# Half-wise start-up projections for the first tile, DRAM token turn for the third tile, and a finer tail for the last tile

A Trainium2 kernel in raw Bass, reviewed for correctness before it was run.

## The reference

~~~python
import numpy as np
import jax
import jax.numpy as jnp
def _softmax(x, axis=-1):
    return jax.nn.softmax(x, axis=axis)
def _gelu(x):
    return jax.nn.gelu(x, approximate=True)
def _silu(x):
    return jax.nn.silu(x)
def _sigmoid(x):
    return jax.nn.sigmoid(x)
def _layernorm(x, axis=-1, eps=1e-05):
    m = jnp.mean(x, axis=axis, keepdims=True)
    v = jnp.var(x, axis=axis, keepdims=True)
    return (x - m) / jnp.sqrt(v + eps)
def _scatter_add(tgt, idx, src, axis=0):
    return tgt.at[idx].add(src)
def _segment_sum(src, seg, n):
    return jax.ops.segment_sum(src, seg, n)
kernel_name = 'mk_sandwich_d1_jaxref_r8_631e5f'
def setup_inputs(seed: int=0):
    np.random.seed(seed)
    _w = jnp.asarray
    def _L0_attn_setup():
        import jax, jax.numpy as jnp
        import numpy as np
        B, N, E, HD = (4, 256, 256, 128)
        E2 = 2 * E
        EPS = 1e-06
        key = jax.random.key(seed)
        ks = jax.random.split(key, 7)
        s = 0.02
        return {'x': jax.random.normal(ks[0], (B, N, E), dtype=jnp.float32), 'Wq1': jax.random.normal(ks[1], (E, HD), dtype=jnp.float32) * s, 'Wq2': jax.random.normal(ks[2], (HD, E2), dtype=jnp.float32) * s, 'Wk1': jax.random.normal(ks[3], (E, HD), dtype=jnp.float32) * s, 'Wk2': jax.random.normal(ks[4], (HD, E2), dtype=jnp.float32) * s, 'Wv': jax.random.normal(ks[5], (E, E2), dtype=jnp.float32) * s, 'Wo': jax.random.normal(ks[6], (E2, E), dtype=jnp.float32) * s, 'norm_w': jnp.ones((E2,), dtype=jnp.float32)}
    _L0_attn_in = _L0_attn_setup()
    def _L0_ffn_setup():
        import jax, jax.numpy as jnp
        import numpy as np
        N_BLOCKS = 6
        DIM = 256
        HIDDEN = 4 * DIM
        LN_EPS = 1e-05
        W_SCALE = 0.02
        def _block(x, w1, b1, w2, b2):
            h = jax.nn.gelu(jnp.einsum('bsd,hd->bsh', x, w1) + b1, approximate=False)
            return jnp.einsum('bsh,dh->bsd', h, w2) + b2 + x
        def _layernorm(x, g, b):
            mu = jnp.mean(x, axis=-1, keepdims=True)
            var = jnp.mean(jnp.square(x - mu), axis=-1, keepdims=True)
            return (x - mu) * jax.lax.rsqrt(var + LN_EPS) * g + b
        key = jax.random.key(seed)
        ks = jax.random.split(key, 4)
        x = jax.random.normal(ks[0], (4, 256, DIM), dtype=jnp.float32)
        W1 = jax.random.normal(ks[1], (N_BLOCKS, HIDDEN, DIM), dtype=jnp.float32) * W_SCALE
        B1 = jnp.zeros((N_BLOCKS, HIDDEN), dtype=jnp.float32)
        W2 = jax.random.normal(ks[2], (N_BLOCKS, DIM, HIDDEN), dtype=jnp.float32) * W_SCALE
        B2 = jnp.zeros((N_BLOCKS, DIM), dtype=jnp.float32)
        LN_G = jnp.ones((N_BLOCKS - 1, DIM), dtype=jnp.float32)
        LN_B = jnp.zeros((N_BLOCKS - 1, DIM), dtype=jnp.float32)
        return {'x': x, 'W1': W1, 'B1': B1, 'W2': W2, 'B2': B2, 'LN_G': LN_G, 'LN_B': LN_B}
    _L0_ffn_in = _L0_ffn_setup()
    _d = {'L0_attn_x': _L0_attn_in['x'], 'L0_attn_Wq1': _L0_attn_in['Wq1'], 'L0_attn_Wq2': _L0_attn_in['Wq2'], 'L0_attn_Wk1': _L0_attn_in['Wk1'], 'L0_attn_Wk2': _L0_attn_in['Wk2'], 'L0_attn_Wv': _L0_attn_in['Wv'], 'L0_attn_Wo': _L0_attn_in['Wo'], 'L0_attn_norm_w': _L0_attn_in['norm_w'], 'L0_ffn_W1': _L0_ffn_in['W1'], 'L0_ffn_B1': _L0_ffn_in['B1'], 'L0_ffn_W2': _L0_ffn_in['W2'], 'L0_ffn_B2': _L0_ffn_in['B2'], 'L0_ffn_LN_G': _L0_ffn_in['LN_G'], 'L0_ffn_LN_B': _L0_ffn_in['LN_B']}
    _x0 = _d['L0_attn_x']
    _d['L0_attn_x'] = jax.random.normal(jax.random.fold_in(jax.random.key(seed), 1), (4, 512, 256), dtype=_x0.dtype)
    del _x0
    return _d
def reference(L0_attn_x, L0_attn_Wq1, L0_attn_Wq2, L0_attn_Wk1, L0_attn_Wk2, L0_attn_Wv, L0_attn_Wo, L0_attn_norm_w, L0_ffn_W1, L0_ffn_B1, L0_ffn_W2, L0_ffn_B2, L0_ffn_LN_G, L0_ffn_LN_B):
    def _L0_attn_ref(x, Wq1, Wq2, Wk1, Wk2, Wv, Wo, norm_w):
        import jax, jax.numpy as jnp
        import numpy as np
        B, N, E, HD = (4, 256, 256, 128)
        E2 = 2 * E
        EPS = 1e-06
        q = jax.nn.silu(x @ Wq1 @ Wq2)
        log_f_raw = x @ Wk1 @ Wk2
        v = x @ Wv
        f = jax.nn.sigmoid(log_f_raw)
        log_f = jax.nn.log_sigmoid(f)
        a = jnp.exp(log_f)
        k = 1.0 - a
        def combine(c1, c2):
            a1, b1 = c1
            a2, b2 = c2
            return (a1 * a2, a2 * b1 + b2)
        _, h = jax.lax.associative_scan(combine, (a, k * v), axis=1)
        out = q * h
        out = out * jax.lax.rsqrt(jnp.mean(out * out, axis=-1, keepdims=True) + EPS)
        out = out * norm_w
        return out @ Wo
    def _L0_ffn_ref(x, W1, B1, W2, B2, LN_G, LN_B):
        import jax, jax.numpy as jnp
        import numpy as np
        N_BLOCKS = 6
        DIM = 256
        HIDDEN = 4 * DIM
        LN_EPS = 1e-05
        W_SCALE = 0.02
        def _block(x, w1, b1, w2, b2):
            h = jax.nn.gelu(jnp.einsum('bsd,hd->bsh', x, w1) + b1, approximate=False)
            return jnp.einsum('bsh,dh->bsd', h, w2) + b2 + x
        def _layernorm(x, g, b):
            mu = jnp.mean(x, axis=-1, keepdims=True)
            var = jnp.mean(jnp.square(x - mu), axis=-1, keepdims=True)
            return (x - mu) * jax.lax.rsqrt(var + LN_EPS) * g + b
        for i in range(N_BLOCKS):
            x = _block(x, W1[i], B1[i], W2[i], B2[i])
            if i < N_BLOCKS - 1:
                x = _layernorm(x, LN_G[i], LN_B[i])
        return x
    x = L0_attn_x
    x = x + _layernorm(_L0_attn_ref(_layernorm(x, axis=-1), L0_attn_Wq1, L0_attn_Wq2, L0_attn_Wk1, L0_attn_Wk2, L0_attn_Wv, L0_attn_Wo, L0_attn_norm_w), axis=-1)
    x = x + _layernorm(_L0_ffn_ref(_layernorm(x, axis=-1), L0_ffn_W1, L0_ffn_B1, L0_ffn_W2, L0_ffn_B2, L0_ffn_LN_G, L0_ffn_LN_B), axis=-1)
    return x
_drawn_inputs = setup_inputs
def setup_inputs(seed=0):
    import zlib
    import numpy as np
    out = dict(_drawn_inputs(seed))
    spreads = {'L0_attn_norm_w': (1.0, 0.2),
     'L0_ffn_B1': (0.0, 0.1),
     'L0_ffn_B2': (0.0, 0.1),
     'L0_ffn_LN_G': (1.0, 0.2),
     'L0_ffn_LN_B': (0.0, 0.1)}
    factors = {'L0_attn_Wk1': 6.352, 'L0_attn_Wk2': 6.374}
    for name, (base, spread) in spreads.items():
        noise = np.random.default_rng([zlib.crc32(name.encode()), seed]).standard_normal(out[name].shape)
        drawn = base * np.exp(spread * noise) if base else spread * noise
        out[name] = jnp.asarray(drawn.astype(out[name].dtype))
    for name, factor in factors.items():
        out[name] = (out[name] * factor).astype(out[name].dtype)
    return out
~~~

## The kernel before

This version passed the check below.

Parts that the change does not touch are left out, as marked.

~~~python
import numpy as np
import concourse.bass as bass
from concourse import mybir
from contextlib import ExitStack
NT = 4
NB = 6
SPIN = 15
TAIL = 2
TOK = 512
TAIL = 2
LAG = 3
RING = 4
EARLY = 2
XR = 4
HR = 4
SR = 2
EPS_LN = 1e-5
EPS_RMS = 1e-6
A_AT = [0.0, 20.4, 55.5, 91.9]
A_LONG = [22.0, 31.5, 43.7, 43.1]
F_AT = 50.01
W_AT = 10.46
F_MIX = 5.97
F_STEP = 2.62
LASTS = {"sync": 0.45, "scalar": 0.62, "vector": 0.68, "gpsimd": 1.3, "tensor": 1.52,
         "_st": 0.41, "_mv": 0.16, "_nm": 0.6, "_rs": 1.05, "_ve": 0.22, "_ng": 0.22, "_nb": 0.22, "ms": 0.16,
         "turn": 0.6, "turned": 0.6, "zk": 0.84, "zq": 0.84, "rms": 0.6, "proj": 1.6, "ua": 1.07, "u": 0.62,
         "t1": 0.6, "t2": 0.72, "a": 0.73, "scan": 1.28, "olo": 0.8, "o": 0.68, "ssum": 1.36,
         "f_rs": 0.75, "f_nm": 0.41, "x1": 0.8, "ghi": 0.7, "gf": 0.66,
         "wp_hi": 1.06, "wv_hi": 1.06, "wo_hi": 1.06, "wq1_hi": 0.42, "wk1_hi": 0.42,
         "wp_lo": 1.45, "wq2_lo": 1.45, "wk2_lo": 1.45, "wv_lo": 2.4, "wo_lo": 2.4, "wq1_lo": 0.42, "wk1_lo": 0.8,
         "wo_scaled": 1.9, "wo_sum": 1.15, "wo_mean": 0.16, "bias": 0.23, "nw": 0.22,
         "sum1": 1.45, "sum2": 1.45, "mu": 0.27, "va": 0.27, "vae": 0.16, "rsd": 2.92, "nn": 0.74, "y": 0.74,
         "ft": 0.38, "pre": 0.4, "end": 1.6, "fin0": 0.41, "fin1": 0.75,
         "mhalf": 0.1, "quarter": 0.1, "half": 0.1, "one": 0.06, "warm": 2.9, "idle_in": 0.53, "spin": 5.7}
FREE = {"sync": 0.0, "scalar": 0.11, "vector": 0.09, "gpsimd": 0.05, "tensor": 0.16}
HOP = 0.07
LAND = 2.1
RATE = 2.4e5
def arrange(queues, ring_free, slot_free, moved):
    todo = {e: sorted(q, key=lambda o: (o[0], o[1])) for e, q in queues.items()}
    order = {e: [] for e in queues}
    clock = {e: 0.0 for e in queues}
    ends, issued = {}, set()
    banks, bank_of, prior = [None] * (RING + EARLY), {}, {}
    shut = set()
    slots, slot_of = [None] * XR, {}
    wire = 0.0
    def kept(who):
        if who[0] != "mm1":
            return shut
        last = who[1] == 4 * NB - 1
        return shut | set(range(RING - 2 if last else RING, RING + EARLY))
    def lasts(e, done):
        if done is None:
# ... lines 56 to 152 left out
def sandwich(nc, x, wq1, wk1, wq2, wk2, wv, wo, nw, w1, b1, w2, b2, lng, lnb, ident_in, out):
    f32 = mybir.dt.float32
    f32r = mybir.dt.float32r
    ALU = mybir.AluOpType
    ACT = mybir.ActivationFunctionType
    ctx = ExitStack()
    with ctx:
        def sb(name, shape, dt=f32):
            return ctx.enter_context(nc.sbuf_tensor(name, shape, dt))
        X = sb("X", [128, NT, 4, 256])
        R = sb("R", [128, NT, 4, 256])
        XH = sb("XH", [128, XR, 2, TOK], f32r)
        XL = sb("XL", [128, XR, 2, TOK], f32r)
        WH = sb("WH", [128, 2, 4096], f32r)
        WL = sb("WL", [128, 2, 4096], f32r)
        STG = sb("STG", [128, SR, 1024])
        HH = sb("HH", [128, HR, TOK], f32r)
        HL = sb("HL", [128, HR, TOK], f32r)
        BS = sb("BS", [128, NB * 2])
        LG = sb("LG", [128, NB * 2 - 2])
        LB = sb("LB", [128, NB * 2 - 2])
        SA = sb("SA", [128, TOK])
        TB = sb("TB", [128, TOK])
        MB = sb("MB", [128, 2, TOK])
# ... lines 177 to 180 left out
        MU = sb("MU", [128, 16])
        VS = sb("VS", [128, 16])
        VN = sb("VN", [128, 16])
        RN = sb("RN", [128, 16])
        FB = sb("FB", [128, TOK])
        AB = sb("AB", [128, 2, TOK])
        KB = sb("KB", [128, 2, TOK])
        QB = sb("QB", [128, 4, TOK])
        SB = sb("SB", [128, 4, TOK])
        UH = sb("UH", [128, 2, TOK], f32r)
        UL = sb("UL", [128, 2, TOK], f32r)
        OH = sb("OH", [128, 2, TOK], f32r)
        OL = sb("OL", [128, 2, TOK], f32r)
        B1 = sb("B1", [128, NB * 8])
        NW = sb("NW", [128, 4])
        ID = sb("ID", [128, 128])
        ONE = sb("ONE", [128, 1])
        WARM = sb("WARM", [128, 1])
        QU = sb("QU", [128, 1])
        MH = sb("MH", [128, 16])
        ST = sb("ST", [128, NT, 4, 6])
        MV = sb("MV", [128, NT, 4, 2])
        VE = sb("VE", [128, NT, 4])
        RS = sb("RS", [128, NT, 4])
        MS = sb("MS", [128, NT, 4])
        NM = sb("NM", [128, NT, 4])
        NBS = sb("NBS", [128, NT, 4])
        HALF = sb("HALF", [128, 1])
        BK = [ctx.enter_context(nc.psum_tensor(f"BK{i}", [128, TOK], f32)) for i in range(8)]
        PA = [BK[6], BK[7]]
        ACC = [[BK[4], BK[5]], [BK[6], BK[7]]]
        TURNS = nc.dram_tensor("turns", (3, TOK, 256), f32, kind="Internal").ap()
        SUMS = nc.dram_tensor("sums", (4 * NB, 2, 128, 16), f32, kind="Internal").ap()
        queues = {e: [] for e in ("sync", "scalar", "vector", "gpsimd", "tensor")}
        sems, place = {}, {}
        ring_free, slot_free = {}, {}
        bank_of, slot_of, moved = {}, {}, {}
        def op(engine, key, waits, emit, done=None, step=1):
            queues[engine].append((key, len(queues[engine]), waits, emit, done, step))
        def product(key, waits, emit, done, freed):
            ring_free[done] = freed
            op("tensor", key, [*waits, ("ring", done)], lambda e: emit(e, bank_of[done]), done)
        def load(key, dst, src, name, waits=(), engine="sync"):
            moved[name] = 4 * int(np.prod(dst.shape))
            op(engine, key, waits, lambda e: e.dma_start(dst, src), name, 16)
        AW = {"q1": 0, "k1": 256, "q2": 512, "k2": 1024, "v": 1536, "o": 2560}
        raw = {"q1": R[:, 3, 0, :], "k1": R[:, 3, 1, :],
               "q2": R[:, 3, 2:4, :].rearrange("p a n -> p (a n)"),
               "k2": R[:, 2, 0:2, :].rearrange("p a n -> p (a n)"),
               "v": R[:, 1, :, :].rearrange("p a n -> p (a n)"),
               "o": STG[:, 0, :]}
        size = {"q1": 256, "k1": 256, "q2": 512, "k2": 512, "v": 1024, "o": 1024}
        srcs = {"q1": wq1, "k1": wk1, "q2": wq2, "k2": wk2, "v": wv, "o": wo}
        for c in range(4):
            load(-100 + c, X[:, 0, c, :], x[0][:, c, :], (f"ldx0{c}",),
                 engine="sync" if c % 2 == 0 else "scalar")
        for w, key in (("q1", -97), ("k1", -96), ("q2", -93), ("k2", -92), ("v", -91)):
            load(key, raw[w], srcs[w], ("ldw_" + w,))
        load(-95, ID[:, :], ident_in, ("ldid",))
        for t in range(1, NT):
            load(-80 + t, X[:, t, :, :], x[t], (f"ldx{t}",))
        load(-85, NW[:, :], nw, ("ldnw",))
        load(-84, raw["o"], srcs["o"], ("ldw_o",))
        load(-70, B1[:, :], b1, ("ldb1",))
        load(-69, BS[:, :], b2, ("ldb2",))
        load(-68, LG[:, :], lng, ("ldlg",))
        load(-67, LB[:, :], lnb, ("ldlb",))
        op("vector", -100, [], lambda e: e.memset(ONE[:, :], 1.0), ("one",))
        op("gpsimd", -100, [], lambda e: e.memset(MH[:, :], -0.5), ("mhalf",))
        op("gpsimd", -99, [], lambda e: e.memset(QU[:, :], 0.25), ("quarter",))
        op("gpsimd", -98.9, [], lambda e: e.memset(HALF[:, :], 0.5), ("half",))
        op("gpsimd", -4, [("ldnw",)], lambda e: e.tensor_scalar(NW[:, :], NW[:, :], -1.0, 1.0, ALU.mult, ALU.mult), ("nw",))
        op("gpsimd", -98, [], lambda e: e.memset(OH[:, 0, :].bitcast(f32), 1.0), ("idle_in",))
        def spin(e):
            for i in range(SPIN):
                r = e.matmul(PA[1][:, :], OH[:, 0, 0:128], OH[:, 0, :], start=True, stop=True)
            return r
        op("tensor", -100, [("idle_in",)], spin, ("spin",))
        op("scalar", -96.5, [("one",)], lambda e: e.activation(WARM[:, :], ONE[:, :], ACT.Gelu), ("warm",))
        def split(key, src, hi, lo, name, ready, hi_waits=(), lo_waits=(), lo_engine="gpsimd"):
            op("scalar", key, [*ready, *hi_waits],
               lambda e: e.activation(hi, src, ACT.Copy), (name + "_hi",))
            op(lo_engine, key + 0.5, [(name + "_hi",), *ready, *lo_waits],
               lambda e: e.tensor_tensor(lo, src, hi.bitcast(f32), ALU.subtract), (name + "_lo",))
        for w, key in (("q1", -60), ("k1", -59), ("q2", -12.6), ("k2", -12.4), ("v", -12.2)):
            a, early = AW[w], w in ("q1", "k1")
            split(key, raw[w], WH[:, 1, a:a + size[w]], WL[:, 1, a:a + size[w]], "w" + w, [("ldw_" + w,)],
                  hi_waits=[("after", ("xhi", "l1", 0, 1))] if w == "v" else [],
                  lo_waits=[("f_nm", c) for c in range(4)], lo_engine="vector" if early else "gpsimd")
        op("gpsimd", -2, [("ldw_o",), ("nw",)],
           lambda e: e.tensor_tensor(STG[:, 0, :].rearrange("p (m n) -> p m n", m=4),
                                     STG[:, 0, :].rearrange("p (m n) -> p m n", m=4),
                                     NW[:, :].unsqueeze(2).to_broadcast([128, 4, 256]), ALU.mult),
           ("wo_scaled",))
        split(0.5, raw["o"], WH[:, 1, 2560:3584], WL[:, 1, 2560:3584], "wo", [("wo_scaled",)])
        def piece(p):
            b, i = (p - 1) // 4, (p - 1) % 4
            src = (w1 if i < 2 else w2)[b][:, (i % 2) * 1024:(i % 2) * 1024 + 1024]
            return b, i, src, 1024 * i
        for p in range(1, 1 + 4 * NB):
            b, i, src, a = piece(p)
            if b == 0:
# ... lines 283 to 308 left out
        op("gpsimd", 5.0, [("ldb2",), ("ldlb",)],
           lambda e: e.tensor_tensor(BS[:, 2:], BS[:, 2:], LB[:, :], ALU.add), ("bias",))
        def feat(t, k):
            return R[:, t, :, k * 128:(k + 1) * 128]
        def by_chunk(ap):
            return ap.rearrange("p (c m) -> p c m", c=4)
        def stats(key, name, t, src, ready, gap=0.0):
# ... lines 316 to 334 left out
            op("gpsimd", key + gap * 4 + 0.7, [(name + "_rs", t), (name + "_ng", t)],
               lambda e: e.tensor_tensor(NBS[:, t, :], NM[:, t, :], RS[:, t, :], ALU.mult), (name + "_nb", t))
        def norm(key, name, t, dst, src, gap=0.0, extra=()):
            for c in range(4):
                op("scalar", key + gap * c, [(name + "_nb", t), (name + "_rs", t), *extra],
# ... lines 340 to 342 left out
        def first_norm(K, src, ready):
            for c in range(4):
                op("vector", K + 0.4 * c, ready(c), lambda e, c=c: e.bn_stats(ST[:, 0, c, :], src(c)), ("f_st", c))
                op("vector", K + 0.4 * c + 0.2, [("f_st", c)],
                   lambda e, c=c: e.bn_aggr(MV[:, 0, c, :], ST[:, 0, c, :]), ("f_mv", c))
            for h in range(2):
                two = slice(2 * h, 2 * h + 2)
                op("gpsimd", K + 1 + h, [("f_mv", 2 * h), ("f_mv", 2 * h + 1)],
                   lambda e, two=two: e.tensor_scalar(VE[:, 0, two], MV[:, 0, two, 1], EPS_LN, 1.0, ALU.add, ALU.mult),
                   ("f_ve", h))
                op("gpsimd", K + 1.2 + h, [("f_ve", h), ("mhalf",)],
                   lambda e, two=two: e.tensor_tensor(RS[:, 0, two], VE[:, 0, two], MH[:, 0:2], ALU.pow), ("f_rs", h))
            for c in range(4):
                op("vector", K + 2 + c, [("f_rs", c // 2), ("f_mv", c)],
                   lambda e, c=c: e.tensor_scalar(R[:, 0, c, :], src(c), MV[:, 0, c, 0:1], RS[:, 0, c:c + 1],
                                                  ALU.subtract, ALU.mult), ("f_nm", c))
            slot_free["l1", 0] = ("v", 0, 3)
            for k in range(2):
                def tr(e, bank, cs, k=k):
                    for c in cs:
                        m = e.transpose(bank[:, c * 128:(c + 1) * 128], R[:, 0, c, k * 128:(k + 1) * 128], ID[:, :])
                    return m
                ev = ("turn", "l1", 0, k)
                product(K + 4 + 0.1 * k, [("f_nm", 0), ("f_nm", 1), ("ldid",)],
                        lambda e, bank, tr=tr: tr(e, bank, (0, 1)), ev, ("xlo", "l1", 0, k))
                op("tensor", K + 6 + 0.1 * k, [("f_nm", 2), ("f_nm", 3), ("after", ev)],
                   lambda e, tr=tr, ev=ev: tr(e, bank_of[ev], (2, 3)), ("turned", k))
                op("scalar", K + 6.5 + 0.1 * k, [("turned", k), ("slot", "l1", 0)],
                   lambda e, k=k, ev=ev: e.activation(XH[:, slot_of["l1", 0], k, :], bank_of[ev][:, :], ACT.Copy),
                   ("xhi", "l1", 0, k))
                op("vector", K + 7 + 0.1 * k, [("xhi", "l1", 0, k), ("slot", "l1", 0)],
                   lambda e, k=k, ev=ev: e.tensor_tensor(XL[:, slot_of["l1", 0], k, :], bank_of[ev][:, :],
                                                         XH[:, slot_of["l1", 0], k, :].bitcast(f32), ALU.subtract),
                   ("xlo", "l1", 0, k))
        def turn(key, name, t, ready, last_use, gap=1.2):
            slot_free[name, t] = last_use
            for k in range(2):
                def tr(e, bank, k=k):
                    for c in range(4):
                        m = e.transpose(bank[:, c * 128:(c + 1) * 128], R[:, t, c, k * 128:(k + 1) * 128], ID[:, :])
                    return m
                ev = ("turn", name, t, k)
                product(key + gap * k, [*ready, ("ldid",)], tr, ev, ("xlo", name, t, k))
                op("scalar", key + gap * k + 0.8, [ev, ("slot", name, t)],
                   lambda e, k=k, ev=ev: e.activation(XH[:, slot_of[name, t], k, :], bank_of[ev][:, :], ACT.Copy),
                   ("xhi", name, t, k))
                if name == "l3":
                    op("scalar", key + gap * k + 1.3, [ev, ("after", ("xhi", name, t, k))],
                       lambda e, k=k, ev=ev: e.activation(feat(t, k), by_chunk(bank_of[ev][:, :]), ACT.Copy),
                       ("xn", t, k))
                op("vector", key + gap * k + 1.5,
                   [("xhi", name, t, k), ("slot", name, t)] + ([("xn", t, k)] if name == "l3" else []),
                   lambda e, k=k, ev=ev: e.tensor_tensor(XL[:, slot_of[name, t], k, :], bank_of[ev][:, :],
                                                         XH[:, slot_of[name, t], k, :].bitcast(f32), ALU.subtract),
                   ("xlo", name, t, k))
        def xt(name, t, k):
            return XH[:, slot_of[name, t], k, :], XL[:, slot_of[name, t], k, :]
        def mm3(e, dst, pairs, first=True, last=True, fresh=None):
            todo = []
            for (sh, sl), (mh, ml) in pairs:
# ... lines 403 to 405 left out
            return r
        def w_att(name, a, n):
            a += AW[name]
            return WH[:, 1, a:a + n], WL[:, 1, a:a + n]
        for t in range(NT):
            A, LONG = A_AT[t], A_LONG[t]
            def x_of(c, t=t):
                return X[:, t, c, :]
            def p_of(c):
                return PA[c // 2][:, (c % 2) * 256:(c % 2) * 256 + 256]
            x_in = (lambda c: [(f"ldx0{c}",)]) if t == 0 else (lambda c, t=t: [(f"ldx{t}",)])
# ... lines 417 to 419 left out
            else:
                stats(A - 16, "l1", t, x_of, x_in, 0.5)
                norm(A - 11, "l1", t, R[:, t], x_of, 0.5, raw_done)
                turn(A - 7.5, "l1", t, [("l1_nm", t, c) for c in range(4)], ("v", t, 3))
            for q in range(2):
                w = ("q1", "k1")[q]
                ev = ("u", t, q)
                half = ("ua", t, q)
                def up_hi(e, bank, w=w, t=t):
                    for k in range(2):
                        (wh, wl), (xh, xl) = w_att(w, 128 * k, 128), xt("l1", t, k)
                        e.matmul(bank[:, :], wl, xh, start=(k == 0), stop=False)
                        r = e.matmul(bank[:, :], wh, xh, start=False, stop=False)
                    return r
                def up_lo(e, w=w, t=t, half=half):
                    for k in range(2):
                        (wh, wl), (xh, xl) = w_att(w, 128 * k, 128), xt("l1", t, k)
                        r = e.matmul(bank_of[half][:, :], wh, xl, start=False, stop=(k == 1))
                    return r
                product(A - 3 + q, [("xhi", "l1", t, k) for k in range(2)] + [(f"w{w}_lo",)], up_hi, half, ("ulo", t, q))
                op("tensor", A - 2.9 + q, [("xlo", "l1", t, k) for k in range(2)] + [("after", half)], up_lo, ev)
                ufree = [] if t < 1 else [("zq" if q == 0 else "zk", t - 1, 3)]
                op("scalar", A - 2 + q, [ev, *ufree],
                   lambda e, q=q, half=half: e.activation(UH[:, q, :], bank_of[half][:, :], ACT.Copy), ("uhi", t, q))
                op("vector", A - 1.4 + q, [("uhi", t, q), *ufree],
                   lambda e, q=q, half=half: e.tensor_tensor(UL[:, q, :], bank_of[half][:, :],
                                                             UH[:, q, :].bitcast(f32), ALU.subtract), ("ulo", t, q))
            for m in range(4):
                ev = ("zq", t, m)
                product(A + 0.8 * m, [("ulo", t, 0), ("wq2_lo",)] + ([("after", ("v", t - 1, 3))] if t else []),
                        lambda e, bank, m=m: mm3(e, bank[:, :], [(w_att("q2", 128 * m, 128), (UH[:, 0, :], UL[:, 0, :]))]),
                        ev, ("q", t, m))
                used = [(n, t - 1, m) for n in ("osq", "ohi", "olo")] if t else []
                op("scalar", A + 0.9 + 0.8 * m, [ev, *used],
                   lambda e, m=m, ev=ev: e.activation(QB[:, m, :], bank_of[ev][:, :], ACT.Tanh, scale=0.5), ("tq", t, m))
                op("vector", A + 1.6 + 0.8 * m, [("tq", t, m), ev],
                   lambda e, m=m, ev=ev: e.scalar_tensor_tensor(QB[:, m, :], QB[:, m, :], 1.0, bank_of[ev][:, :],
                                                                ALU.add, ALU.mult), ("q", t, m))
            for m in range(4):
                M = A + 2.0 + (LONG - 2) / 4 * m
                i = 4 * t + m
                p = i % 2
                def before(name, d=2, i=i):
                    return [(name, (i - d) // 4, (i - d) % 4)] if i >= d else []
                zk, v = ("zk", t, m), ("v", t, m)
# ... lines 465 to 493 left out
                def proj(e, p=p, m=m):
# ... lines 495 to 501 left out
                    return r
                op("tensor", M + 8.8, [("olo", t, m), ("ohi", t, m), ("wo_lo",)]
                   + ([("after", ("proj", t, m - 1))] if m else [("l2_nm", t - 1, c) for c in range(4)] if t else []), proj, ("proj", t, m))
            for m in range(1, 4):
                op("gpsimd", A + 2.0 + (LONG - 2) / 4 * m + 8.6,
                   [("osq", t, m), ("osq", t, 0) if m == 1 else ("ssum", t, m - 1)],
                   lambda e, m=m: e.tensor_tensor(SB[:, 0, :], SB[:, 0, :], SB[:, m, :], ALU.add), ("ssum", t, m))
            def rms(e, bank):
                for c in range(4):
                    r = e.matmul(bank[:, c:c + 1], SB[:, 0, c * 128:(c + 1) * 128], ONE[:, :],
                                 start=(c == 0), stop=True, skip_group_check=True)
                return r
            Z = M + 9.5
            product(Z, [("ssum", t, 3), ("one",)], rms, ("rms", t), ("ms", t))
            op("vector", Z + 0.3, [("rms", t)],
               lambda e, t=t: e.tensor_scalar(MS[:, t, :], bank_of["rms", t][:, 0:4], EPS_LN / 512, 16 * EPS_RMS * EPS_LN,
                                              ALU.mult, ALU.add), ("ms", t))
            stats(Z + 1, "l2", t, p_of, lambda c, t=t: [("proj", t, m) for m in range(4)], 0.4)
            norm(Z + 4.5, "l2", t, R[:, t], p_of, 0.3, [("turned", k) if t == 0 else ("turn", "l1", t, k) for k in range(2)])
            for c in range(4):
                op("gpsimd", Z + 5.5 + 0.6 * c, [("l2_nm", t, c)],
                   lambda e, t=t, c=c: e.tensor_tensor(X[:, t, c, :], X[:, t, c, :], R[:, t, c, :], ALU.add),
                   ("x1", t, c))
            stats(Z + 7, "l3", t, x_of, lambda c, t=t: [("x1", t, c)], 0.4)
            norm(Z + 11.5, "l3", t, R[:, t], x_of, 0.3, [("x1", t, c) for c in range(4)])
            turn(Z + 13, "l3", t, [("l3_nm", t, c) for c in range(4)], ("mm1", t, 7))
        def gather(key, n, s, part, whole, ready, free):
            put = (f"put{s + 1}", n)
            load(key, SUMS[n, s], part, put, [ready])
            src = SUMS[n, s].rearrange("(g q) b -> q g b", g=4)
            for h in range(4):
                load(key + 2.5 + 0.1 * h, whole[32 * h:32 * h + 32], src, (f"got{s + 1}", n, h), [put, *free])
        def layer_norm(E, n, b, t):
            p, name = n % 2, f"f{b}"
            def before(*names):
                return [(x[:-1], n - 1, 1) if x in ("nn1", "ctr1") else (x, n - 1) for x in names if n]
            op("gpsimd", E + 1.5, [("y", n, 0), ("y", n, 1), *before("tr2")],
# ... lines 539 to 587 left out
        END = [ACC[0][0], ACC[0][1], BK[RING - 2], BK[RING - 1]]
        ends = []
        def to_tokens(key, who, place, t, tmp, ready):
            rows = TURNS[place].rearrange("(b j) f -> j b f", j=32)
            for k in range(2):
                op("vector", key + 0.7 * k, ready(k), lambda e, k=k: e.transpose(by_chunk(tmp[k]), feat(t, k)), ("swap", *who, k))
                for g in range(4):
                    a = 128 * k + 32 * g
                    load(key + 1 + 0.7 * k + 0.1 * g, rows[:, :, a:a + 32],
                         tmp[k][32 * g:32 * g + 32].rearrange("j (b i) -> j b i", i=32), (f"away{place}", k, g), [("swap", *who, k)])
            load(key + 6, R[:, t, :, :], TURNS[place].rearrange("(c p) f -> p c f", c=4), ("tokens", *who),
                 [(f"away{place}", 1, 3)])
        def inject(K, n, t, b):
            for k in range(2):
                op("scalar", K - 12 + 0.7 * k, [("xlo", f"f{b - 1}", t, k), ("bias",), ("ldb2",)],
                   lambda e, k=k: e.activation(feat(t, k), feat(t, k), ACT.Identity,
                                               bias=BS[:, 2 * b + k:2 * b + k + 1]), ("res", k))
            to_tokens(K - 10, ("last",), 2, t, [QB[:, k, :] for k in range(2)],
                      lambda k: [("res", k), *((x, NT - 1, k) for x in ("ohi", "osq", "olo"))])
            for c in range(4):
                op("scalar", K - 1 + 0.2 * c, [("tokens", "last"), *(("y", n - 2, k) for k in range(2)),
                                               *([("claim", RING - 4 + c)] if c >= 2 else [])],
                   lambda e, c=c: e.activation(END[c][:, 0:256], R[:, t, c, :], ACT.Copy), ("pre", c))
        def last_tile(E, n, t, b):
            done = [(x, n, j) for j in range(8 - TAIL, 8) for x in ("hlo", "ghi")]
            done += [("wp_lo", 3 + 4 * b + i, h) for i in range(2) for h in range(2)]
            for c in range(4):
                def both(e, c=c):
                    for f in ends[8 - TAIL:]:
                        r = f(e, chunks=(c,))
                    return r
                K = E + 1.4 * c
                op("tensor", E - 2 + 0.5 * c, [*done, ("after", ("mm2", n, 7 - TAIL) if c == 0 else ("end", c - 1))],
                   both, ("end", c))
                half = AB[:, c // 2, 256 * (c % 2):256 * (c % 2) + 256]
                op("vector", K + 0.4, [("end", c)], lambda e, c=c: e.bn_stats(ST[:, t, c, :], END[c][:, 0:256]), ("z_st", n, c))
                op("vector", K + 0.5, [("z_st", n, c)], lambda e, c=c: e.bn_aggr(MV[:, t, c, :], ST[:, t, c, :]), ("z_mv", n, c))
                op("gpsimd", K + 0.8, [("z_mv", n, c)],
                   lambda e, c=c: e.tensor_scalar(VE[:, t, c:c + 1], MV[:, t, c, 1:2], EPS_LN, 1.0, ALU.add, ALU.mult),
                   ("z_ve", n, c))
                op("gpsimd", K + 0.9, [("z_ve", n, c), ("mhalf",)],
                   lambda e, c=c: e.tensor_tensor(RS[:, t, c:c + 1], VE[:, t, c:c + 1], MH[:, 0:1], ALU.pow),
                   ("z_rs", n, c))
                op("scalar", K + 0.8, [("z_mv", n, c)],
                   lambda e, c=c: e.activation(MS[:, t, c:c + 1], MV[:, t, c, 0:1], ACT.Copy, scale=-1.0), ("z_ng", c))
                op("scalar", K + 0.9, [("z_ng", c), ("end", c)],
                   lambda e, c=c, half=half: e.activation(half, END[c][:, 0:256], ACT.Identity, bias=MS[:, t, c:c + 1]),
                   ("z_ct", c))
                op("vector", K + 2.0, [("z_ct", c), ("z_rs", n, c), ("pre", c)],
                   lambda e, c=c, half=half: e.scalar_tensor_tensor(R[:, t, c, :], half, RS[:, t, c:c + 1], X[:, t, c, :],
                                                                    ALU.mult, ALU.add), ("fin0", t, c))
                load(K + 3, out[t][:, c, :], R[:, t, c, :], ("stored", t, c), [("fin0", t, c)])
        for n in range(4 * NB):
            b, t = n // 4, n % 4
            src = "l3" if b == 0 else f"f{b - 1}"
            acc = 0 if n < 2 else (n + 1) % 2
            for j in range(8):
                g = 8 * n + j
                K = f_key(g)
                def at(name, d, g=g):
                    return [(name, (g - d) // 8, (g - d) % 8)] if g >= d else []
                ev = ("mm1", n, j)
                if j == 0:
                    steps2 = []
                def mm1(e, bank, b=b, t=t, j=j, src=src):
                    return mm3(e, bank[:, :], [((WH[:, b % 2, 1024 * k + 128 * j:1024 * k + 128 * j + 128],
                                                 WL[:, b % 2, 1024 * k + 128 * j:1024 * k + 128 * j + 128]),
                                                xt(src, t, k)) for k in range(2)])
# ... lines 656 to 664 left out
                op("vector", K + 2.9, [("gf", n, j), ("ghi", n, j), *at("mm2", HR)],
                   lambda e, ev=ev, hs=hs: e.tensor_tensor(HL[:, hs, :], bank_of[ev][:, :], HH[:, hs, :].bitcast(f32),
                                                           ALU.subtract), ("hlo", n, j))
                def mm2(e, b=b, j=j, hs=hs, acc=acc):
                    for k in range(2):
                        a = 2048 + 256 * j + 128 * k
# ... lines 671 to 674 left out
                    return r
                def by_token(e, chunks=range(4), b=b, j=j, hs=hs):
                    a = 2048 + 256 * j
                    wh, wl = WH[:, b % 2, a:a + 256], WL[:, b % 2, a:a + 256]
# ... lines 679 to 689 left out
                if n == 4 * NB - 1:
                    ends.append(by_token)
                    if j == 0:
                        inject(f_key(g + LAG) + 1.2, n, t, b)
                        free = [("pre", c) for c in range(4)]
                    if j >= 8 - TAIL:
                        continue
                    mm2 = by_token
                op("tensor", f_key(g + LAG) + 1.3, [("hlo", n, j), ("ghi", n, j), *(("wp_lo", 3 + 4 * b + i, h) for i in range(2) for h in range(2)), *free],
                   mm2, ("mm2", n, j))
            E = f_key(8 * n + 7 + LAG) + 3.0
            if n == 4 * NB - 1:
                last_tile(E, n, t, b)
                continue
            for k in range(2):
                op("vector", E + 0.7 * k, [("mm2", n, 7), ("ldb2",), ("bias",)],
                   lambda e, t=t, k=k, acc=acc, b=b: e.scalar_tensor_tensor(
                       feat(t, k), by_chunk(ACC[acc][k][:, :]), BS[:, 2 * b + k:2 * b + k + 1], feat(t, k),
                       ALU.add, ALU.add), ("y", n, k))
            if b < NB - 1:
                layer_norm(E, n, b, t)
                continue
            def token(c, acc=acc):
                return ACC[acc][c // 2][:, (c % 2) * 256:(c % 2) * 256 + 256]
            if t < 2:
                to_tokens(E + 1.5, ("tile", t), t, t, [SA[:, :], TB[:, :]],
                          lambda k, n=n, t=t: [("y", n, k), ("red2", 4 * NB - 5)] + ([("away0", 1, 3)] if t else []))
                def token(c, t=t):
                    return R[:, t, c, :]
            for c in range(4):
                def tr(e, t=t, c=c, token=token):
                    for k in range(2):
                        m = e.transpose(token(c)[:, 128 * k:128 * k + 128], feat(t, k)[:, c, :], ID[:, :])
                    return m
                K = E + 2 + 1.3 * c
                if t < 2:
                    seen = all_in = [("tokens", "tile", t)]
                    K += 12
                else:
                    op("tensor", K, [("y", n, k) for k in range(2)], tr, ("ft", n, c))
                    seen, all_in = [("ft", n, c | 1)], [("ft", n, d) for d in range(4)]
                op("vector", K + 0.5, seen, lambda e, t=t, c=c, token=token: e.bn_stats(ST[:, t, c, :], token(c)),
                   ("z_st", n, c))
                op("vector", K + 0.9, [("z_st", n, c)],
                   lambda e, t=t, c=c: e.bn_aggr(MV[:, t, c, :], ST[:, t, c, :]), ("z_mv", n, c))
                op("gpsimd", K + 1.2, [("z_mv", n, c)],
                   lambda e, t=t, c=c: e.tensor_scalar(VE[:, t, c:c + 1], MV[:, t, c, 1:2], EPS_LN, 1.0, ALU.add, ALU.mult),
                   ("z_ve", n, c))
                op("gpsimd", K + 1.3, [("z_ve", n, c), ("mhalf",)],
                   lambda e, t=t, c=c: e.tensor_tensor(RS[:, t, c:c + 1], VE[:, t, c:c + 1], MH[:, 0:1], ALU.pow),
                   ("z_rs", n, c))
                op("vector", K + 2.0, [("z_rs", n, c), *all_in],
                   lambda e, t=t, c=c, token=token: e.tensor_scalar(R[:, t, c, :], token(c), MV[:, t, c, 0:1],
                                                                    RS[:, t, c:c + 1], ALU.subtract, ALU.mult),
                   ("z_nm", n, c))
                eng = "gpsimd" if c % 2 else "vector"
                op(eng, K + 2.5, [("z_nm", n, c)],
                   lambda e, t=t, c=c: e.tensor_tensor(R[:, t, c, :], R[:, t, c, :], X[:, t, c, :], ALU.add),
                   (f"fin{c % 2}", t, c))
                load(K + 3, out[t][:, c, :], R[:, t, c, :], ("stored", t, c), [(f"fin{c % 2}", t, c)])
        op("sync", 1e9, [("stored", NT - 1, 3)], lambda e: None)
        order, banks, slots, prior = arrange(queues, ring_free, slot_free, moved)
        bank_of.update((d, BK[i]) for d, i in banks.items())
        slot_of.update(slots)
        owner = {}
        for e, q in order.items():
            for key, _, waits, emit, done, step in q:
                if done is None:
                    continue
                s = done[0]
                if s not in sems:
                    sems[s] = [ctx.enter_context(nc.semaphore("s_" + s)), 0]
# ... lines 762 to 767 left out
        def issue(eng, name):
            seen = {}
            for key, _, waits, emit, done, step in order[name]:
                for w in waits:
                    w = resolve(w)
# ... lines 773 to 779 left out
                if done is not None:
                    last.then_inc(sems[done[0]][0], step)
        block = ctx.enter_context(nc.Block())
        @block.sync
# ... lines 784 to 797 left out
def kernel(**inputs):
# ... lines 799 to 820 left out
    for name, v in feat.items():
        v = np.ascontiguousarray(v)
        arrays[f"in_{name}"] = v
        args.append(nc.dram_tensor(f"in_{name}", v.shape, mybir.dt.from_np(v.dtype), kind="ExternalInput").ap())
    out = nc.dram_tensor("out_0", (4, 128, 4, 256), mybir.dt.float32, kind="ExternalOutput").ap()
# ... lines 826 to 830 left out
~~~

## The change

The change shortens both ends of the kernel. At the start, tile 0 is transposed and split in token halves, so the first up-projections can run piecewise as each half and each low weight part arrives. At the end, tile 2 is brought back to token order through DRAM like tiles 0 and 1. The last three hidden steps of the final tile are issued chunk by chunk, and part of its variance arithmetic moves to ScalarE. Duration estimates and warm-up length are retuned to match.

~~~diff
--- before.py
+++ after.py
@@ -3,12 +3,11 @@
 from concourse import mybir
 from contextlib import ExitStack
 NT = 4
 NB = 6
-SPIN = 15
-TAIL = 2
+SPIN = 13
+TAIL = 3
 TOK = 512
-TAIL = 2
 LAG = 3
 RING = 4
 EARLY = 2
 XR = 4
@@ -30,10 +29,10 @@
          "wp_hi": 1.06, "wv_hi": 1.06, "wo_hi": 1.06, "wq1_hi": 0.42, "wk1_hi": 0.42,
          "wp_lo": 1.45, "wq2_lo": 1.45, "wk2_lo": 1.45, "wv_lo": 2.4, "wo_lo": 2.4, "wq1_lo": 0.42, "wk1_lo": 0.8,
          "wo_scaled": 1.9, "wo_sum": 1.15, "wo_mean": 0.16, "bias": 0.23, "nw": 0.22,
          "sum1": 1.45, "sum2": 1.45, "mu": 0.27, "va": 0.27, "vae": 0.16, "rsd": 2.92, "nn": 0.74, "y": 0.74,
-         "ft": 0.38, "pre": 0.4, "end": 1.6, "fin0": 0.41, "fin1": 0.75,
-         "mhalf": 0.1, "quarter": 0.1, "half": 0.1, "one": 0.06, "warm": 2.9, "idle_in": 0.53, "spin": 5.7}
+         "ft": 0.38, "pre": 0.4, "end": 0.52, "part": 0.52, "z_vs": 0.2, "z_ng": 0.2, "z_ct": 0.47, "z_rs": 0.55, "eps": 0.1, "fin0": 0.41, "fin1": 0.75,
+         "mhalf": 0.1, "quarter": 0.1, "half": 0.1, "one": 0.06, "warm": 2.9, "idle_in": 0.53, "spin": 5.3, "up_a": 0.39, "up_z": 0.39, "up_b": 0.39, "up_c": 0.39, "up_d": 0.39, "up_e": 0.39}
 FREE = {"sync": 0.0, "scalar": 0.11, "vector": 0.09, "gpsimd": 0.05, "tensor": 0.16}
 HOP = 0.07
 LAND = 2.1
 RATE = 2.4e5
@@ -205,12 +204,13 @@
         MS = sb("MS", [128, NT, 4])
         NM = sb("NM", [128, NT, 4])
         NBS = sb("NBS", [128, NT, 4])
         HALF = sb("HALF", [128, 1])
+        EPS = sb("EPS", [128, 1])
         BK = [ctx.enter_context(nc.psum_tensor(f"BK{i}", [128, TOK], f32)) for i in range(8)]
         PA = [BK[6], BK[7]]
         ACC = [[BK[4], BK[5]], [BK[6], BK[7]]]
-        TURNS = nc.dram_tensor("turns", (3, TOK, 256), f32, kind="Internal").ap()
+        TURNS = nc.dram_tensor("turns", (4, TOK, 256), f32, kind="Internal").ap()
         SUMS = nc.dram_tensor("sums", (4 * NB, 2, 128, 16), f32, kind="Internal").ap()
         queues = {e: [] for e in ("sync", "scalar", "vector", "gpsimd", "tensor")}
         sems, place = {}, {}
         ring_free, slot_free = {}, {}
@@ -247,8 +247,9 @@
         load(-67, LB[:, :], lnb, ("ldlb",))
         op("vector", -100, [], lambda e: e.memset(ONE[:, :], 1.0), ("one",))
         op("gpsimd", -100, [], lambda e: e.memset(MH[:, :], -0.5), ("mhalf",))
         op("gpsimd", -99, [], lambda e: e.memset(QU[:, :], 0.25), ("quarter",))
+        op("gpsimd", 60, [], lambda e: e.memset(EPS[:, :], EPS_LN), ("eps",))
         op("gpsimd", -98.9, [], lambda e: e.memset(HALF[:, :], 0.5), ("half",))
         op("gpsimd", -4, [("ldnw",)], lambda e: e.tensor_scalar(NW[:, :], NW[:, :], -1.0, 1.0, ALU.mult, ALU.mult), ("nw",))
         op("gpsimd", -98, [], lambda e: e.memset(OH[:, 0, :].bitcast(f32), 1.0), ("idle_in",))
         def spin(e):
@@ -261,13 +262,13 @@
             op("scalar", key, [*ready, *hi_waits],
                lambda e: e.activation(hi, src, ACT.Copy), (name + "_hi",))
             op(lo_engine, key + 0.5, [(name + "_hi",), *ready, *lo_waits],
                lambda e: e.tensor_tensor(lo, src, hi.bitcast(f32), ALU.subtract), (name + "_lo",))
-        for w, key in (("q1", -60), ("k1", -59), ("q2", -12.6), ("k2", -12.4), ("v", -12.2)):
+        for w, key in (("q1", -60), ("k1", -11.5), ("q2", -12.6), ("k2", -12.4), ("v", -12.2)):
             a, early = AW[w], w in ("q1", "k1")
-            split(key, raw[w], WH[:, 1, a:a + size[w]], WL[:, 1, a:a + size[w]], "w" + w, [("ldw_" + w,)],
-                  hi_waits=[("after", ("xhi", "l1", 0, 1))] if w == "v" else [],
-                  lo_waits=[("f_nm", c) for c in range(4)], lo_engine="vector" if early else "gpsimd")
+            split(-59 if w == "k1" else key, raw[w], WH[:, 1, a:a + size[w]], WL[:, 1, a:a + size[w]], "w" + w, [("ldw_" + w,)],
+                  hi_waits=[("after", ("xhi", "l1", 0, 1))] if w in ("k2", "v") else [],
+                  lo_waits=[("f_nm", c) for c in range(4)] + ([("after", ("xlo", "l1", 0, 1))] if w == "k1" else []), lo_engine="vector" if early else "gpsimd")
         op("gpsimd", -2, [("ldw_o",), ("nw",)],
            lambda e: e.tensor_tensor(STG[:, 0, :].rearrange("p (m n) -> p m n", m=4),
                                      STG[:, 0, :].rearrange("p (m n) -> p m n", m=4),
                                      NW[:, :].unsqueeze(2).to_broadcast([128, 4, 256]), ALU.mult),
@@ -356,25 +357,48 @@
                 op("vector", K + 2 + c, [("f_rs", c // 2), ("f_mv", c)],
                    lambda e, c=c: e.tensor_scalar(R[:, 0, c, :], src(c), MV[:, 0, c, 0:1], RS[:, 0, c:c + 1],
                                                   ALU.subtract, ALU.mult), ("f_nm", c))
             slot_free["l1", 0] = ("v", 0, 3)
-            for k in range(2):
-                def tr(e, bank, cs, k=k):
-                    for c in cs:
-                        m = e.transpose(bank[:, c * 128:(c + 1) * 128], R[:, 0, c, k * 128:(k + 1) * 128], ID[:, :])
+            for h in range(2):
+                ev = ("turn", "l1", 0, h)
+                def both(ap):
+                    return ap.rearrange("p (k m) -> p k m", k=2)
+                def tr(e, bank, h=h):
+                    for k in range(2):
+                        for c in (2 * h, 2 * h + 1):
+                            o = 256 * k + 128 * (c % 2)
+                            m = e.transpose(bank[:, o:o + 128], R[:, 0, c, k * 128:(k + 1) * 128], ID[:, :])
                     return m
-                ev = ("turn", "l1", 0, k)
-                product(K + 4 + 0.1 * k, [("f_nm", 0), ("f_nm", 1), ("ldid",)],
-                        lambda e, bank, tr=tr: tr(e, bank, (0, 1)), ev, ("xlo", "l1", 0, k))
-                op("tensor", K + 6 + 0.1 * k, [("f_nm", 2), ("f_nm", 3), ("after", ev)],
-                   lambda e, tr=tr, ev=ev: tr(e, bank_of[ev], (2, 3)), ("turned", k))
-                op("scalar", K + 6.5 + 0.1 * k, [("turned", k), ("slot", "l1", 0)],
-                   lambda e, k=k, ev=ev: e.activation(XH[:, slot_of["l1", 0], k, :], bank_of[ev][:, :], ACT.Copy),
-                   ("xhi", "l1", 0, k))
-                op("vector", K + 7 + 0.1 * k, [("xhi", "l1", 0, k), ("slot", "l1", 0)],
-                   lambda e, k=k, ev=ev: e.tensor_tensor(XL[:, slot_of["l1", 0], k, :], bank_of[ev][:, :],
-                                                         XH[:, slot_of["l1", 0], k, :].bitcast(f32), ALU.subtract),
-                   ("xlo", "l1", 0, k))
+                product(K + 4 + 2 * h, [("f_nm", 2 * h), ("f_nm", 2 * h + 1), ("ldid",)], tr, ev, ("xlo", "l1", 0, h))
+                part = slice(256 * h, 256 * h + 256)
+                op("scalar", K + 4.5 + 2 * h, [ev, ("slot", "l1", 0)],
+                   lambda e, ev=ev, part=part: e.activation(XH[:, slot_of["l1", 0], :, part], both(bank_of[ev][:, :]),
+                                                            ACT.Copy), ("xhi", "l1", 0, h))
+                op("vector", K + 5 + 2 * h, [("xhi", "l1", 0, h), ("slot", "l1", 0)],
+                   lambda e, ev=ev, part=part: e.tensor_tensor(XL[:, slot_of["l1", 0], :, part], both(bank_of[ev][:, :]),
+                                                               XH[:, slot_of["l1", 0], :, part].bitcast(f32),
+                                                               ALU.subtract), ("xlo", "l1", 0, h))
+        def first_up(K, q):
+            w = ("q1", "k1")[q]
+            half, ev = ("up_a", 0, q), ("up_z", 0, q)
+            def some(what, h, first=False, last=False):
+                part = slice(256 * h, 256 * h + 256)
+                def emit(e, bank=None):
+                    bank = bank_of[half] if bank is None else bank
+                    for k in range(2):
+                        (wh, wl), (xh, xl) = w_att(w, 128 * k, 128), xt("l1", 0, k)
+                        s, m = {"hh": (wh, xh), "lh": (wl, xh), "hl": (wh, xl)}[what]
+                        r = e.matmul(bank[:, part], s, m[:, part], start=first and k == 0, stop=last and k == 1,
+                                     skip_group_check=True)
+                    return r
+                return emit
+            product(K, [("xhi", "l1", 0, 0), (f"w{w}_hi",), *([("after", ("up_z", 0, 0))] if q else [])], some("hh", 0, True), half, ("ulo", 0, q))
+            op("tensor", K + 0.3, [("xhi", "l1", 0, 1), ("after", half)], some("hh", 1), ("up_b", q))
+            op("tensor", K + 0.4, [("xlo", "l1", 0, 0), ("after", half)], some("hl", 0), ("up_c", q))
+            op("tensor", K + 0.5, [(f"w{w}_lo",), ("after", half)], some("lh", 0), ("up_d", q))
+            op("tensor", K + 0.6, [(f"w{w}_lo",), ("after", ("up_b", q))], some("lh", 1), ("up_e", q))
+            op("tensor", K + 0.7, [("xlo", "l1", 0, 1), *(("after", (f"up_{x}", q)) for x in "bcde")],
+               some("hl", 1, last=True), ev)
         def turn(key, name, t, ready, last_use, gap=1.2):
             slot_free[name, t] = last_use
             for k in range(2):
                 def tr(e, bank, k=k):
@@ -422,10 +446,10 @@
                 norm(A - 11, "l1", t, R[:, t], x_of, 0.5, raw_done)
                 turn(A - 7.5, "l1", t, [("l1_nm", t, c) for c in range(4)], ("v", t, 3))
             for q in range(2):
                 w = ("q1", "k1")[q]
-                ev = ("u", t, q)
-                half = ("ua", t, q)
+                ev = ("u", t, q) if t else ("up_z", t, q)
+                half = ("ua", t, q) if t else ("up_a", t, q)
                 def up_hi(e, bank, w=w, t=t):
                     for k in range(2):
                         (wh, wl), (xh, xl) = w_att(w, 128 * k, 128), xt("l1", t, k)
                         e.matmul(bank[:, :], wl, xh, start=(k == 0), stop=False)
@@ -435,10 +459,13 @@
                     for k in range(2):
                         (wh, wl), (xh, xl) = w_att(w, 128 * k, 128), xt("l1", t, k)
                         r = e.matmul(bank_of[half][:, :], wh, xl, start=False, stop=(k == 1))
                     return r
-                product(A - 3 + q, [("xhi", "l1", t, k) for k in range(2)] + [(f"w{w}_lo",)], up_hi, half, ("ulo", t, q))
-                op("tensor", A - 2.9 + q, [("xlo", "l1", t, k) for k in range(2)] + [("after", half)], up_lo, ev)
+                if t == 0:
+                    first_up(A - 3 + q, q)
+                else:
+                    product(A - 3 + q, [("xhi", "l1", t, k) for k in range(2)] + [(f"w{w}_lo",)], up_hi, half, ("ulo", t, q))
+                    op("tensor", A - 2.9 + q, [("xlo", "l1", t, k) for k in range(2)] + [("after", half)], up_lo, ev)
                 ufree = [] if t < 1 else [("zq" if q == 0 else "zk", t - 1, 3)]
                 op("scalar", A - 2 + q, [ev, *ufree],
                    lambda e, q=q, half=half: e.activation(UH[:, q, :], bank_of[half][:, :], ACT.Copy), ("uhi", t, q))
                 op("vector", A - 1.4 + q, [("uhi", t, q), *ufree],
@@ -516,9 +543,9 @@
             op("vector", Z + 0.3, [("rms", t)],
                lambda e, t=t: e.tensor_scalar(MS[:, t, :], bank_of["rms", t][:, 0:4], EPS_LN / 512, 16 * EPS_RMS * EPS_LN,
                                               ALU.mult, ALU.add), ("ms", t))
             stats(Z + 1, "l2", t, p_of, lambda c, t=t: [("proj", t, m) for m in range(4)], 0.4)
-            norm(Z + 4.5, "l2", t, R[:, t], p_of, 0.3, [("turned", k) if t == 0 else ("turn", "l1", t, k) for k in range(2)])
+            norm(Z + 4.5, "l2", t, R[:, t], p_of, 0.3, [("turn", "l1", t, k) for k in range(2)])
             for c in range(4):
                 op("gpsimd", Z + 5.5 + 0.6 * c, [("l2_nm", t, c)],
                    lambda e, t=t, c=c: e.tensor_tensor(X[:, t, c, :], X[:, t, c, :], R[:, t, c, :], ALU.add),
                    ("x1", t, c))
@@ -601,40 +628,42 @@
             for k in range(2):
                 op("scalar", K - 12 + 0.7 * k, [("xlo", f"f{b - 1}", t, k), ("bias",), ("ldb2",)],
                    lambda e, k=k: e.activation(feat(t, k), feat(t, k), ACT.Identity,
                                                bias=BS[:, 2 * b + k:2 * b + k + 1]), ("res", k))
-            to_tokens(K - 10, ("last",), 2, t, [QB[:, k, :] for k in range(2)],
+            to_tokens(K - 10, ("last",), 3, t, [QB[:, k, :] for k in range(2)],
                       lambda k: [("res", k), *((x, NT - 1, k) for x in ("ohi", "osq", "olo"))])
             for c in range(4):
                 op("scalar", K - 1 + 0.2 * c, [("tokens", "last"), *(("y", n - 2, k) for k in range(2)),
                                                *([("claim", RING - 4 + c)] if c >= 2 else [])],
                    lambda e, c=c: e.activation(END[c][:, 0:256], R[:, t, c, :], ACT.Copy), ("pre", c))
         def last_tile(E, n, t, b):
-            done = [(x, n, j) for j in range(8 - TAIL, 8) for x in ("hlo", "ghi")]
-            done += [("wp_lo", 3 + 4 * b + i, h) for i in range(2) for h in range(2)]
+            steps = []
+            weights = [("wp_lo", 3 + 4 * b + i, h) for i in range(2) for h in range(2)]
+            before = ("mm2", n, 7 - TAIL)
+            for j, c in [(5, 0), (6, 0), (5, 1), (7, 0), (6, 1), (7, 1)] + [(j, c) for c in (2, 3) for j in (5, 6, 7)]:
+                ev = ("end", c) if j == 7 else ("part", j, c)
+                op("tensor", E - 2.4 + 0.36 * len(steps), [("hlo", n, j), ("ghi", n, j), *weights, ("after", before)],
+                   lambda e, j=j, c=c: ends[j](e, chunks=(c,)), ev)
+                steps.append(ev)
+                before = ev
             for c in range(4):
-                def both(e, c=c):
-                    for f in ends[8 - TAIL:]:
-                        r = f(e, chunks=(c,))
-                    return r
                 K = E + 1.4 * c
-                op("tensor", E - 2 + 0.5 * c, [*done, ("after", ("mm2", n, 7 - TAIL) if c == 0 else ("end", c - 1))],
-                   both, ("end", c))
                 half = AB[:, c // 2, 256 * (c % 2):256 * (c % 2) + 256]
                 op("vector", K + 0.4, [("end", c)], lambda e, c=c: e.bn_stats(ST[:, t, c, :], END[c][:, 0:256]), ("z_st", n, c))
                 op("vector", K + 0.5, [("z_st", n, c)], lambda e, c=c: e.bn_aggr(MV[:, t, c, :], ST[:, t, c, :]), ("z_mv", n, c))
-                op("gpsimd", K + 0.8, [("z_mv", n, c)],
-                   lambda e, c=c: e.tensor_scalar(VE[:, t, c:c + 1], MV[:, t, c, 1:2], EPS_LN, 1.0, ALU.add, ALU.mult),
-                   ("z_ve", n, c))
-                op("gpsimd", K + 0.9, [("z_ve", n, c), ("mhalf",)],
+                op("scalar", K + 0.7, [("z_mv", n, c), ("eps",)],
+                   lambda e, c=c: e.activation(VE[:, t, c:c + 1], MV[:, t, c, 1:2], ACT.Identity, bias=EPS[:, :]),
+                   ("z_vs", c))
+                op("gpsimd", K + 0.9, [("z_vs", c), ("mhalf",)],
                    lambda e, c=c: e.tensor_tensor(RS[:, t, c:c + 1], VE[:, t, c:c + 1], MH[:, 0:1], ALU.pow),
                    ("z_rs", n, c))
                 op("scalar", K + 0.8, [("z_mv", n, c)],
                    lambda e, c=c: e.activation(MS[:, t, c:c + 1], MV[:, t, c, 0:1], ACT.Copy, scale=-1.0), ("z_ng", c))
                 op("scalar", K + 0.9, [("z_ng", c), ("end", c)],
                    lambda e, c=c, half=half: e.activation(half, END[c][:, 0:256], ACT.Identity, bias=MS[:, t, c:c + 1]),
                    ("z_ct", c))
-                op("vector", K + 2.0, [("z_ct", c), ("z_rs", n, c), ("pre", c)],
+                op("vector", K + 2.0, [("z_ct", c), ("z_rs", n, c), ("pre", c),
+                                      *([("after", ("z_mv", n, min(c + 2, 3)))])],
                    lambda e, c=c, half=half: e.scalar_tensor_tensor(R[:, t, c, :], half, RS[:, t, c:c + 1], X[:, t, c, :],
                                                                     ALU.mult, ALU.add), ("fin0", t, c))
                 load(K + 3, out[t][:, c, :], R[:, t, c, :], ("stored", t, c), [("fin0", t, c)])
         for n in range(4 * NB):
@@ -708,28 +737,16 @@
                        ALU.add, ALU.add), ("y", n, k))
             if b < NB - 1:
                 layer_norm(E, n, b, t)
                 continue
-            def token(c, acc=acc):
-                return ACC[acc][c // 2][:, (c % 2) * 256:(c % 2) * 256 + 256]
-            if t < 2:
-                to_tokens(E + 1.5, ("tile", t), t, t, [SA[:, :], TB[:, :]],
-                          lambda k, n=n, t=t: [("y", n, k), ("red2", 4 * NB - 5)] + ([("away0", 1, 3)] if t else []))
-                def token(c, t=t):
-                    return R[:, t, c, :]
+            to_tokens(E + 1.5, ("tile", t), t, t, [SA[:, :], TB[:, :]],
+                      lambda k, n=n, t=t: [("y", n, k), ("red2", 4 * NB - 5)] + ([(f"away{t - 1}", 1, 3)] if t else []))
+            def token(c, t=t):
+                return R[:, t, c, :]
             for c in range(4):
-                def tr(e, t=t, c=c, token=token):
-                    for k in range(2):
-                        m = e.transpose(token(c)[:, 128 * k:128 * k + 128], feat(t, k)[:, c, :], ID[:, :])
-                    return m
                 K = E + 2 + 1.3 * c
-                if t < 2:
-                    seen = all_in = [("tokens", "tile", t)]
-                    K += 12
-                else:
-                    op("tensor", K, [("y", n, k) for k in range(2)], tr, ("ft", n, c))
-                    seen, all_in = [("ft", n, c | 1)], [("ft", n, d) for d in range(4)]
-                op("vector", K + 0.5, seen, lambda e, t=t, c=c, token=token: e.bn_stats(ST[:, t, c, :], token(c)),
+                K += 12
+                op("vector", K + 0.5, [("tokens", "tile", t)], lambda e, t=t, c=c, token=token: e.bn_stats(ST[:, t, c, :], token(c)),
                    ("z_st", n, c))
                 op("vector", K + 0.9, [("z_st", n, c)],
                    lambda e, t=t, c=c: e.bn_aggr(MV[:, t, c, :], ST[:, t, c, :]), ("z_mv", n, c))
                 op("gpsimd", K + 1.2, [("z_mv", n, c)],
@@ -737,9 +754,9 @@
                    ("z_ve", n, c))
                 op("gpsimd", K + 1.3, [("z_ve", n, c), ("mhalf",)],
                    lambda e, t=t, c=c: e.tensor_tensor(RS[:, t, c:c + 1], VE[:, t, c:c + 1], MH[:, 0:1], ALU.pow),
                    ("z_rs", n, c))
-                op("vector", K + 2.0, [("z_rs", n, c), *all_in],
+                op("vector", K + 2.0, [("z_rs", n, c), ("tokens", "tile", t)],
                    lambda e, t=t, c=c, token=token: e.tensor_scalar(R[:, t, c, :], token(c), MV[:, t, c, 0:1],
                                                                     RS[:, t, c:c + 1], ALU.subtract, ALU.mult),
                    ("z_nm", n, c))
                 eng = "gpsimd" if c % 2 else "vector"
~~~

## The check

The check is the build for the chip, then a run in the instruction-level simulator with its race detector on. The run must end, and the outputs must be finite and agree with the reference within bounds. The ways it can end:

A. it passes
B. a data race: two accesses to the same memory (SBUF, PSUM or DRAM) that nothing orders, a PSUM bank conflict among them
C. a semaphore race: a wait that different increments can meet, or an increment or clear that is not ordered with a wait and can change what the wait sees
D. deadlock or hang: instructions wait on each other for ever, whether the build finds the cycle, the simulator stops, or the run times out
E. NaN or inf turns up in an output or on the way
F. wrong values: finite, but they differ from the reference by more than the check allows
G. a read of memory that was never written or still holds another tile's data, or an access out of bounds
H. the build refuses the kernel: no space, an operand or instruction that the hardware rules do not allow, or a check of the builder such as low-precision accumulation
I. the chip stops the program with an error

## The review, before the run

**First transpose.** `tr` writes column `256*k + 128*(c%2)`. `both` views the bank as `[k, 256]`, and the target is `XH[:, slot, :, 256h:256h+256]`, so token `128*c+i` lands where `xt("l1", 0, k)` expects it. The two halves use separate ring banks. `xlo` waits `xhi`, which waits `ev`, so freeing a bank on `("xlo","l1",0,h)` covers both readers. Scalar writes half 1 while TensorE reads half 0, but the bytes are disjoint. The l2 norm now waits both `("turn","l1",0,k)` before overwriting `R[:,0]`. No visible op or wait still refers to `turned`.

**first_up.** For each q the six steps are hh0, hh1, hl0, lh0, lh1 and hl1, each over both k. That is every product the old code formed, once per column half.
- Only hh0 with k=0 has `start=True`. By the Trainium skill's PSUM page, this clears the written bits of the whole bank. The first hh1 matmul therefore overwrites columns 256–511, and later ones add.
- All other steps are `after` `half`, and lh1 is after hh1. `rms` already uses this one-start, many-column idiom.
- Each operand is waited on: `w_hi` and `xhi 0` at the product, `xhi 1` at `up_b`, `xlo 0` at `up_c`, `w_lo` at `up_d` and `up_e`, and `xlo 1` at `up_z`.
- `up_z` is last in TensorE order, so `uhi` waiting on it sees the full bank. Only its second matmul carries `stop`, but every matmul has `skip_group_check=True`.

**Weight splits.** The new `after` edges pair VectorE with VectorE (`wk1_lo`, `xlo`) and ScalarE with ScalarE (`wk2_hi`, `xhi`). No path leads back, so there is no cycle. `wq1_lo` at key -59.5 already waited on later-keyed `f_nm`, so the arranger must be able to skip blocked operations.

**Tail.** TAIL=3 leaves j=5,6,7 to `last_tile`, which matches its hard-coded list. `ends` has eight entries. The largest visible wait, `at("mm2", HR)`, reaches (23,3), which still exists. Per chunk the order is 5, 6, 7, and each chunk owns its own END bank. The chain starts after `("mm2",23,4)`, and each step waits `hlo`, `ghi` and the weights. VectorE `z_st` and ScalarE `z_ct` read one bank, ordered through `z_mv` and `z_ng`. `fin0` after `z_mv(c+2)` stays on VectorE and is not circular.

**EPS path.** `EPS` is memset under `eps`, and `z_vs` waits it. `z_rs` waits `z_vs`. Earlier GpSimd reads of `VE[:,3]` precede the ScalarE write through the l3 norm's `_rs` wait.

**Tile 2 through DRAM.** `TURNS` grows to 4 and the last tile moves to place 3, so no DRAM slot is shared. SA/TB reuse waits `(f"away{t - 1}", 1, 3)`, the eighth copy, so all of tile 1's reads have landed. The tokens DMA overwrites `R[:,2]` only after both swaps. ACC[1] loses a user. The final `stored` wait still follows every earlier store by key: tile 2 ends near E23, and the last tile begins storing at E23+3.

**Least trusted place.** `tokens` is one semaphore for tiles 0, 1, 2 and `last`. By key, `last` is issued near E22-3 and tile 2 near E22+7.5. `pre` waits for `last`, yet nothing visible makes tile 2's DMA wait for `pre`. The formal order rests on the shared sync queue. The passing version had a similar looseness between `last` and tile 1: `swap last` at about E21+11.8 precedes `z_st(21)` at E21+14.5. A sync-queue `stored(1,0)` at E21+17, just before `last` at E21+17.8, might have ordered them. About 10 µs separates the two transfers now, so the values hold.

**Space.** SBUF is tight, at about 204 KiB from the visible tensors. `EPS` adds one word per partition. Semaphores grow by about seven names.

**Numerics.** The split products are unchanged apart from summation order. Variance plus epsilon is the same fp32 sum.

Chances: A 71%, B 5%, C 10%, D 4%, E 1%, F 3%, G 2%, H 3%, I 1%.

Forecast: A

## The result

The version passed the check. It also gave the right result on a Trainium2 chip.

## Which parts matter

Each of these was run through the same check:

- the change without its part at lines 7 to 35 (from `SPIN = 15`) of the kernel before: passed the check

## Why

The version passes and is right on a chip. The reasons below come from the printed lines. Slips marked "not run" are readings.

**Piecewise up-projection of tile 0.** One PSUM bank now takes six TensorE steps per `q`, two matmuls each, on two column halves. The flag is `start=first and k == 0`, and only `some("hh", 0, True)` sets `first`, so the bank sees one start. By the Trainium skill's PSUM page, a start clears the written bits of the whole 2 KiB bank and leaves the data. The first `hh` matmul on columns 256 to 511 therefore overwrites, and every later one adds.

A second start in `up_b` would clear half 0's bits as well. A step on half 0 issued after it would then overwrite what half 0 had summed, and tile 0's projection would be wrong (not run).

The reader is held back by `("after", (f"up_{x}", q)) for x in "bcde"` on the step that signals `up_z`, and `uhi` waits `up_z`. Without the `after` on `up_d`, no printed wait would keep it ahead of `up_z`. Were it placed behind, ScalarE could read a bank that TensorE still writes (not run).

**Transpose by token halves.** `tr` fills `256 * k + 128 * (c % 2)`, and `both` reads the bank back as two groups of 256. Token block `c` thus lands in columns `128c` of `XH` for both feature halves. `xlo` waits `xhi`, which waits `ev`. The bank is released on `("xlo", "l1", 0, h)`, after both readers.

**The third tile through DRAM.** `TURNS` has four places, and the last tile moves from 2 to 3. Had it stayed at 2, tile 2 and the last tile would have written and read the same DRAM rows under the same `away2` event names (not run). Tile 2 reuses `SA` and `TB` under `(f"away{t - 1}", 1, 3)`. By key that is the eighth of eight copies on its semaphore, so the full count stands behind it if the arranged order keeps the keys' order.

**Epsilon on ScalarE.** `EPS` is written under `eps`, `z_vs` waits `eps`, and the power on GpSimd waits `z_vs`.

**The tail.** With `TAIL = 3`, the loop skips `j` of 5, 6 and 7 by `if j >= 8 - TAIL: continue`, and `last_tile` runs exactly those. Each chunk meets them in the order 5, 6, 7 in its own `END` bank, behind `("mm2", n, 7 - TAIL)`, which is step 4. Each hidden step counts once.

**The run with a part left out.** Putting back lines 7 to 35 restores `SPIN`, `TAIL` and the duration table, and that version passed. It shows that the new durations and the shorter warm-up are not needed to pass the check.

It shows something less comfortable too. With `TAIL = 2`, the visible loop issues step 5, and the hard-coded list issues it again. On the printed lines, the last tile would then add 128 of its 1024 hidden units twice.

A rough estimate puts that share near 0.04 per element beside a residual of about one. The pre-activation spread is near 0.33, the weights are scaled by 0.02, and 128 terms are summed. Either the bounds allow an error of that size or a left-out line prevents the doubling; the run does not say which. So the pass alone is weak proof of the tail, and the match of `TAIL` with the list rests on reading.

**Not settled.** The `tokens` semaphore counts four transfers, and no printed wait makes tile 2's copy follow `pre`. The wait-resolving code is left out. The race detector accepted the schedule it was given.

## On a chip

The check reported no semaphore race in the schedule it ran, but the printed lines do not show what keeps tile 2's `tokens` increments from standing in for those of the last tile. The Trainium skill's DMA page says that two transfers in flight on one semaphore can satisfy a wait before the earlier one has fully landed. That both use it rests on the code; the chip result was right, and it does not show that the order is guaranteed.

## The review in hindsight

The forecast was right. The steps that decided it were the single start per bank with "every product the old code formed, once per column half", and the `tokens` place worked out with keys and left as a risk under C.

The step on the tail was right but could have gone further. "TAIL=3 leaves j=5,6,7 to `last_tile`, which matches its hard-coded list" is true, but it stops there. The review did not ask what a mismatch would do. The line `for j, c in [(5, 0), (6, 0), ...` no longer depends on `TAIL`, so any smaller value repeats a step on the visible code. The run with `TAIL = 2` passed all the same, so unless a left-out line prevents the doubling, the check does not catch this slip and ruling it out rests on the reading.

"About 10 µs separates the two transfers now, so the values hold" takes planned keys for times. That is an argument from likelihood, not an order.

## What to carry to other kernels

When a constant such as a tail length becomes a written-out list, check that both name the same steps: here a version in which they visibly disagreed still passed the comparison. When an accumulation is cut into column pieces of one PSUM bank, check that the one start sits on the first matmul issued in that bank and that the reader waits on a step that is forced to be last. When a transfer gains another user of its semaphore and a wait names less than the total of both, find what keeps the two from being in flight together, since a partial count cannot tell them apart.
